# Self-attention output projection beside the score loop, reworked into row-tiled rounds over four PSUM banks

A Trainium2 kernel in Tile, reviewed for correctness before it was run.

## The reference

~~~python
import numpy as np
import jax
import jax.numpy as jnp
def _softmax(x, axis=-1):
    return jax.nn.softmax(x, axis=axis)
def _gelu(x):
    return jax.nn.gelu(x, approximate=True)
def _silu(x):
    return jax.nn.silu(x)
def _sigmoid(x):
    return jax.nn.sigmoid(x)
def _layernorm(x, axis=-1, eps=1e-05):
    m = jnp.mean(x, axis=axis, keepdims=True)
    v = jnp.var(x, axis=axis, keepdims=True)
    return (x - m) / jnp.sqrt(v + eps)
def _scatter_add(tgt, idx, src, axis=0):
    return tgt.at[idx].add(src)
def _segment_sum(src, seg, n):
    return jax.ops.segment_sum(src, seg, n)
kernel_name = 'mk_xattn_seq_d1_seqx_r4_c0a098'
def setup_inputs(seed: int=0):
    np.random.seed(seed)
    _w = jnp.asarray
    def _rec_inputs():
        import jax
        import jax.numpy as jnp
        _rk = jax.random.key(seed)
        x = 7.22e-05 + 1 * jax.random.normal(jax.random.fold_in(_rk, 1), (2, 1024, 256), jnp.float32)
        _lenS = 1024 - jax.random.randint(jax.random.fold_in(_rk, 7), (2,), 0, max(1, 1024 // 4) + 1, jnp.int32)
        _lenS2 = 154 - jax.random.randint(jax.random.fold_in(_rk, 8), (2,), 0, max(1, 154 // 4) + 1, jnp.int32)
        _ctx_768P = jax.random.normal(jax.random.fold_in(_rk, 11), (2, 16, 192), jnp.float32)
        _ctx_768c = jax.random.dirichlet(jax.random.fold_in(_rk, 511), 0.3 * jnp.ones((16,), jnp.float32), (2, 154))
        _ctx_768t = jnp.einsum('bsk,bkd->bsd', _ctx_768c, _ctx_768P)
        _ctx_768t = _ctx_768t * jax.lax.rsqrt(jnp.mean(jnp.square(_ctx_768t)) + 1e-12) * 0.953939
        ctx_768 = -0.00055796 + 0.999787 * (_ctx_768t + 0.3 * jax.random.normal(jax.random.fold_in(_rk, 611), (2, 154, 192), jnp.float32))
        return (x, ctx_768)
    x, ctx_768 = _rec_inputs()
    def _L0_xattn_setup():
        import jax, jax.numpy as jnp
        import numpy as np
        D_MODEL = 256
        D_COND = 192
        N_HEADS = 16
        D_HEAD = 64
        D_ATTN = N_HEADS * D_HEAD
        D_FF = 4 * D_MODEL
        def _layernorm(x, g, b, eps=1e-05):
            mu = jnp.mean(x, axis=-1, keepdims=True)
            var = jnp.var(x, axis=-1, keepdims=True)
            return (x - mu) * jax.lax.rsqrt(var + eps) * g + b
        def _attention(xq, xkv, wq, wk, wv, wo, bo):
            B, S, _ = xq.shape
            T = xkv.shape[1]
            q = (xq @ wq).reshape(B, S, N_HEADS, D_HEAD)
            k = (xkv @ wk).reshape(B, T, N_HEADS, D_HEAD)
            v = (xkv @ wv).reshape(B, T, N_HEADS, D_HEAD)
            scale = D_HEAD ** (-0.5)
            attn = jnp.einsum('bihd,bjhd->bhij', q, k) * scale
            attn = jax.nn.softmax(attn, axis=-1)
            out = jnp.einsum('bhij,bjhd->bihd', attn, v).reshape(B, S, D_ATTN)
            return out @ wo + bo
        key = jax.random.key(seed)
        ks = jax.random.split(key, 16)
        B, S, T = (8, 256, 64)
        n = jax.random.normal
        inp = {'x': n(ks[0], (B, S, D_MODEL), jnp.float32), 'cond_emb': n(ks[1], (B, T, D_COND), jnp.float32), 'ln1_g': jnp.ones((D_MODEL,), jnp.float32), 'ln1_b': jnp.zeros((D_MODEL,), jnp.float32), 'ln2_g': jnp.ones((D_MODEL,), jnp.float32), 'ln2_b': jnp.zeros((D_MODEL,), jnp.float32), 'ln3_g': jnp.ones((D_MODEL,), jnp.float32), 'ln3_b': jnp.zeros((D_MODEL,), jnp.float32), 'sa_wq': n(ks[2], (D_MODEL, D_ATTN), jnp.float32) * D_MODEL ** (-0.5), 'sa_wk': n(ks[3], (D_MODEL, D_ATTN), jnp.float32) * D_MODEL ** (-0.5), 'sa_wv': n(ks[4], (D_MODEL, D_ATTN), jnp.float32) * D_MODEL ** (-0.5), 'sa_wo': n(ks[5], (D_ATTN, D_MODEL), jnp.float32) * D_ATTN ** (-0.5), 'sa_bo': jnp.zeros((D_MODEL,), jnp.float32), 'ca_wq': n(ks[6], (D_MODEL, D_ATTN), jnp.float32) * D_MODEL ** (-0.5), 'ca_wk': n(ks[7], (D_COND, D_ATTN), jnp.float32) * D_COND ** (-0.5), 'ca_wv': n(ks[8], (D_COND, D_ATTN), jnp.float32) * D_COND ** (-0.5), 'ca_wo': n(ks[9], (D_ATTN, D_MODEL), jnp.float32) * D_ATTN ** (-0.5), 'ca_bo': jnp.zeros((D_MODEL,), jnp.float32), 'ff_w1': n(ks[10], (D_MODEL, 2 * D_FF), jnp.float32) * D_MODEL ** (-0.5), 'ff_b1': jnp.zeros((2 * D_FF,), jnp.float32), 'ff_w2': n(ks[11], (D_FF, D_MODEL), jnp.float32) * D_FF ** (-0.5), 'ff_b2': jnp.zeros((D_MODEL,), jnp.float32)}
        return inp
    _L0_xattn_all = _L0_xattn_setup()
    _L0_xattn_in = {k: v for k, v in _L0_xattn_all.items() if k in ('ln1_g', 'ln1_b', 'ln2_g', 'ln2_b', 'ln3_g', 'ln3_b', 'sa_wq', 'sa_wk', 'sa_wv', 'sa_wo', 'sa_bo', 'ca_wq', 'ca_wk', 'ca_wv', 'ca_wo', 'ca_bo', 'ff_w1', 'ff_b1', 'ff_w2', 'ff_b2')}
    del _L0_xattn_all
    return {'x': x, 'ctx_768': ctx_768, 'L0_xattn_ln1_g': _L0_xattn_in['ln1_g'], 'L0_xattn_ln1_b': _L0_xattn_in['ln1_b'], 'L0_xattn_ln2_g': _L0_xattn_in['ln2_g'], 'L0_xattn_ln2_b': _L0_xattn_in['ln2_b'], 'L0_xattn_ln3_g': _L0_xattn_in['ln3_g'], 'L0_xattn_ln3_b': _L0_xattn_in['ln3_b'], 'L0_xattn_sa_wq': _L0_xattn_in['sa_wq'], 'L0_xattn_sa_wk': _L0_xattn_in['sa_wk'], 'L0_xattn_sa_wv': _L0_xattn_in['sa_wv'], 'L0_xattn_sa_wo': _L0_xattn_in['sa_wo'], 'L0_xattn_sa_bo': _L0_xattn_in['sa_bo'], 'L0_xattn_ca_wq': _L0_xattn_in['ca_wq'], 'L0_xattn_ca_wk': _L0_xattn_in['ca_wk'], 'L0_xattn_ca_wv': _L0_xattn_in['ca_wv'], 'L0_xattn_ca_wo': _L0_xattn_in['ca_wo'], 'L0_xattn_ca_bo': _L0_xattn_in['ca_bo'], 'L0_xattn_ff_w1': _L0_xattn_in['ff_w1'], 'L0_xattn_ff_b1': _L0_xattn_in['ff_b1'], 'L0_xattn_ff_w2': _L0_xattn_in['ff_w2'], 'L0_xattn_ff_b2': _L0_xattn_in['ff_b2']}
def reference(x, ctx_768, L0_xattn_ln1_g, L0_xattn_ln1_b, L0_xattn_ln2_g, L0_xattn_ln2_b, L0_xattn_ln3_g, L0_xattn_ln3_b, L0_xattn_sa_wq, L0_xattn_sa_wk, L0_xattn_sa_wv, L0_xattn_sa_wo, L0_xattn_sa_bo, L0_xattn_ca_wq, L0_xattn_ca_wk, L0_xattn_ca_wv, L0_xattn_ca_wo, L0_xattn_ca_bo, L0_xattn_ff_w1, L0_xattn_ff_b1, L0_xattn_ff_w2, L0_xattn_ff_b2):
    import jax
    import jax.numpy as jnp
    def _L0_xattn_ref(x, cond_emb, ln1_g, ln1_b, ln2_g, ln2_b, ln3_g, ln3_b, sa_wq, sa_wk, sa_wv, sa_wo, sa_bo, ca_wq, ca_wk, ca_wv, ca_wo, ca_bo, ff_w1, ff_b1, ff_w2, ff_b2):
        import jax, jax.numpy as jnp
        import numpy as np
        D_MODEL = 256
        D_COND = 192
        N_HEADS = 16
        D_HEAD = 64
        D_ATTN = N_HEADS * D_HEAD
        D_FF = 4 * D_MODEL
        def _layernorm(x, g, b, eps=1e-05):
            mu = jnp.mean(x, axis=-1, keepdims=True)
            var = jnp.var(x, axis=-1, keepdims=True)
            return (x - mu) * jax.lax.rsqrt(var + eps) * g + b
        def _attention(xq, xkv, wq, wk, wv, wo, bo):
            B, S, _ = xq.shape
            T = xkv.shape[1]
            q = (xq @ wq).reshape(B, S, N_HEADS, D_HEAD)
            k = (xkv @ wk).reshape(B, T, N_HEADS, D_HEAD)
            v = (xkv @ wv).reshape(B, T, N_HEADS, D_HEAD)
            scale = D_HEAD ** (-0.5)
            attn = jnp.einsum('bihd,bjhd->bhij', q, k) * scale
            attn = jax.nn.softmax(attn, axis=-1)
            out = jnp.einsum('bhij,bjhd->bihd', attn, v).reshape(B, S, D_ATTN)
            return out @ wo + bo
        h = _layernorm(x, ln1_g, ln1_b)
        x = _attention(h, h, sa_wq, sa_wk, sa_wv, sa_wo, sa_bo) + x
        h = _layernorm(x, ln2_g, ln2_b)
        x = _attention(h, cond_emb, ca_wq, ca_wk, ca_wv, ca_wo, ca_bo) + x
        h = _layernorm(x, ln3_g, ln3_b)
        p = h @ ff_w1 + ff_b1
        a, gate = (p[..., :D_FF], p[..., D_FF:])
        h = a * jax.nn.gelu(gate, approximate=False) @ ff_w2 + ff_b2
        return h + x
    x = _L0_xattn_ref(x, ctx_768, L0_xattn_ln1_g, L0_xattn_ln1_b, L0_xattn_ln2_g, L0_xattn_ln2_b, L0_xattn_ln3_g, L0_xattn_ln3_b, L0_xattn_sa_wq, L0_xattn_sa_wk, L0_xattn_sa_wv, L0_xattn_sa_wo, L0_xattn_sa_bo, L0_xattn_ca_wq, L0_xattn_ca_wk, L0_xattn_ca_wv, L0_xattn_ca_wo, L0_xattn_ca_bo, L0_xattn_ff_w1, L0_xattn_ff_b1, L0_xattn_ff_w2, L0_xattn_ff_b2)
    return x
_drawn_inputs = setup_inputs
def setup_inputs(seed=0):
    import zlib
    import numpy as np
    out = dict(_drawn_inputs(seed))
    spreads = {'L0_xattn_ln1_g': (1.0, 0.2),
     'L0_xattn_ln1_b': (0.0, 0.1),
     'L0_xattn_ln2_g': (1.0, 0.2),
     'L0_xattn_ln2_b': (0.0, 0.33),
     'L0_xattn_ln3_g': (1.0, 0.2),
     'L0_xattn_ln3_b': (0.0, 0.1),
     'L0_xattn_sa_bo': (0.0, 0.1),
     'L0_xattn_ca_bo': (0.0, 0.1),
     'L0_xattn_ff_b1': (0.0, 0.1),
     'L0_xattn_ff_b2': (0.0, 0.1)}
    factors = {}
    for name, (base, spread) in spreads.items():
        noise = np.random.default_rng([zlib.crc32(name.encode()), seed]).standard_normal(out[name].shape)
        drawn = base * np.exp(spread * noise) if base else spread * noise
        out[name] = jnp.asarray(drawn.astype(out[name].dtype))
    for name, factor in factors.items():
        out[name] = (out[name] * factor).astype(out[name].dtype)
    return out
~~~

## The kernel before

This version passed the check below.

Parts that the change does not touch are left out, as marked.

~~~python
from contextlib import ExitStack
import concourse.bass as bass
import concourse.tile as tile
from concourse import mybir
from concourse.masks import make_identity
from concourse._compat import with_exitstack
F32 = mybir.dt.float32
AF = mybir.ActivationFunctionType
ALU = mybir.AluOpType
AX = mybir.AxisListType
P = 128
EPS = 1e-5
@with_exitstack
def tile_transformer_block(ctx: ExitStack, tc: tile.TileContext, a: dict, out: bass.AP):
    nc = tc.nc
    x, cond = a["x"], a["ctx_768"]
    w = {k[len("L0_xattn_"):]: v for k, v in a.items() if k.startswith("L0_xattn_")}
    B, S, D = x.shape
    T, DC = cond.shape[1:]
    DA = w["sa_wq"].shape[1]
    DF = w["ff_w2"].shape[0]
    DH = 64
    NPAIR = DA // (2 * DH)
    NQ = 4
    HP = NPAIR // NQ
    NT = S // P
    GT = 4
    NG = NT // GT
    NC = D // P
    HR = P // 2
    NH = D // HR
    CC = DC // 2
    KP = T // 2
    KB = 32
    NB = -(-T // KB)
    VC = 2 * P
    HB = 512
    QG = 2 * KB
    TP = NB * KB
    NM = P // QG
    QH = S // 2
    GH = QH // QG
    NK = HB // KB
    TG = HB // T
    NF = DF // P
    SH = GH // 2
    TF = 2
    LAG = SH // 2
    scale = DH ** -0.5
    const = ctx.enter_context(tc.tile_pool(name="const", bufs=1))
    one = ctx.enter_context(tc.tile_pool(name="one", bufs=1))
    wpool = ctx.enter_context(tc.tile_pool(name="w", bufs=1))
    p2 = ctx.enter_context(tc.tile_pool(name="p2", bufs=2))
    small = ctx.enter_context(tc.tile_pool(name="small", bufs=4))
    pt_ = ctx.enter_context(tc.tile_pool(name="pt", bufs=2))
    pp_ = ctx.enter_context(tc.tile_pool(name="pp", bufs=7))
    ps_m = ctx.enter_context(tc.tile_pool(name="ps_m", bufs=2, space=bass.MemoryType.PSUM))
    ps_o = ctx.enter_context(tc.tile_pool(name="ps_o", bufs=2, space=bass.MemoryType.PSUM))
    dram = ctx.enter_context(tc.tile_pool(name="dram", bufs=1, space=bass.MemoryType.DRAM))
    scored = ExitStack()
    ps_s = scored.enter_context(tc.tile_pool(name="ps_s", bufs=2, space=bass.MemoryType.PSUM))
    def mm_tile(name):
        return ps_m.tile([P, HB], F32, tag="mm", name=name)
    def sum_tile(name):
        return ps_o.tile([P, HB], F32, tag="po", name=name)
    xt = {
        (b, g): const.tile([P, GT, D], F32, tag=f"x{b}{g}", name=f"x{b}{g}")
# ... lines 68 to 78 left out
    cols = const.tile([P, n_rows], F32, tag="cols", name="cols")
# ... lines 80 to 86 left out
    rows = pp_.tile([n_rows - n_cols, P], F32, tag="P", name="rows")
# ... lines 88 to 97 left out
    def load_bias(n):
        bias[n] = one.tile([P, D], F32, tag="bias", name=n)
        nc.sync.dma_start(out=bias[n], in_=w[n].partition_broadcast(P))
    def load_rows(pool, tag, name, src, p, queue=nc.sync):
        c = src.shape[0] // p
        t = pool.tile([p, c, src.shape[1]], F32, tag=tag, name=name)
        queue.dma_start(out=t, in_=src.rearrange("(c p) f -> p c f", p=p))
        return t
    def load_slice(name, c0, n, p):
# ... lines 107 to 109 left out
        t = wpool.tile(
# ... lines 111 to 127 left out
    def load_out(kind, b, g):
        t = wo[kind, b, g] = p2.tile([P, HP, D], F32, tag="wo", name=f"{kind}_wo{b}_{g}")
# ... lines 130 to 140 left out
    for b in range(B):
        cn.append(pp_.tile([KP, 2, DC], F32, tag="P", name=f"cn{b}"))
        nc.sync.dma_start(out=cn[b], in_=cond[b].rearrange("(t p) d -> p t d", p=KP))
    load_bias("sa_bo")
    power = const.tile([P, 2], F32, tag="power", name="power")
    nc.gpsimd.memset(power, -0.5)
    ident = const.tile([P, P], F32, tag="ident", name="ident")
    make_identity(nc, ident)
    ctxT = const.tile([CC, 2, B * TP], F32, tag="ctxT", name="ctxT")
    nc.gpsimd.memset(ctxT, 0.0)
    kT = const.tile([P, NPAIR, B * TP], F32, tag="kT", name="kT")
# ... lines 152 to 171 left out
    ends = const.tile([P, DA // 2], F32, tag="ends", name="ends")
# ... lines 173 to 175 left out
    def norm_pieces(kind, b, first=False):
# ... lines 177 to 181 left out
        def stats(t):
            if t == 0:
                st["hT"] = hT[kind, b] = p2.tile(
                    [P, nh, NC * S // nh], F32, tag="hT", name=f"hT_{ln}_{b}")
            if t % 2 == 0:
                st["mv", t] = small.tile([P, 2, 2], F32, tag="mv", name=f"mv_{ln}_{b}_{t}")
            s6 = small.tile([P, 6], F32, tag="st", name=f"st_{ln}_{b}_{t}")
            nc.vector.bn_stats(s6, xt[b, order[t] // GT][:, order[t] % GT, :])
            nc.vector.bn_aggr(st["mv", t // 2 * 2][:, t % 2, :], s6)
        def deviation(t):
            mv = st["mv", t]
            var = small.tile([P, 2], F32, tag="var", name=f"var_{ln}_{b}_{t}")
# ... lines 194 to 196 left out
            rstd = small.tile([P, 2], F32, tag="rstd", name=f"rstd_{ln}_{b}_{t}")
            nc.gpsimd.tensor_tensor(rstd, var, power, ALU.pow)
            st["rstd", t] = rstd
        def normalize(t):
            rstd = st["rstd", t]
            off = small.tile([P, 2], F32, tag="off", name=f"off_{ln}_{b}_{t}")
# ... lines 203 to 206 left out
            xn = pool.tile([P, nh, 2, D // nh], F32, tag=tag, name=f"xn_{ln}_{b}_{t}")
# ... lines 208 to 251 left out
    def add_biases(kind, b):
        bo = {"sa": "sa_bo", "ca": "ca_bo", "ff": "ff_b2"}[kind]
        def add(t):
            xs = xt[b, t // GT][:, t % GT, :]
            nc.gpsimd.tensor_tensor(xs, xs, bias[bo], ALU.add)
# ... lines 257 to 259 left out
    def norm_beside(kind, b):
# ... lines 261 to 268 left out
        for k in range(NT // n + 3):
# ... lines 270 to 277 left out
            for fns in parts:
                if fns:
                    side.append(
                        (any(turns for _, turns in fns), needs, lambda fns=fns: step(fns)))
        if not narrow(kind, b):
            side.append((False, (), lambda: add_biases(kind, b)))
    def two_banks(name):
        return [mm_tile(f"{name}_{r}") for r in range(2)]
    def project_both(pq, wt, h, m, t0=0, n=S // 2, at=0):
        for c in range(NH):
            for f in range(0, P, m):
                for r in range(2):
                    own = slice(r * HR, (r + 1) * HR)
                    nc.tensor.matmul(
                        pq[r][f:f + m, at:at + n], lhsT=wt[own, c, f:f + m],
                        rhs=h[own, c, t0:t0 + n], start=(c == 0), stop=(c == NH - 1),
                        tile_position=(r * HR, f),
                    )
    def take_both(dst, pq, mul=None, t0=0, n=S // 2, shared=False):
        for r in range(2):
            k0, own = r * S // 2 + t0, pq[r][:, :n]
            if mul is not None:
                if shared and r:
                    nc.vector.tensor_scalar(
                        dst[:, k0:k0 + n], own, mul, 1.0, op0=ALU.mult, op1=ALU.mult)
                else:
# ... lines 304 to 307 left out
            if shared and r:
                nc.vector.tensor_copy(dk, own)
            else:
                nc.scalar.copy(dk, own)
    def project_self_values(v, pv, wt, h, i0, n, soon):
        for i in range(i0, i0 + n):
            for c in range(NH):
                for r in range(2):
                    own = slice(r * HR, (r + 1) * HR)
                    nc.tensor.matmul(
                        pv[r][:, i * P:(i + 1) * P], lhsT=h[own, c, i * P:(i + 1) * P],
                        rhs=wt[own, c, :], start=(c == 0), stop=(c == NH - 1),
                        tile_position=(r * HR, 0),
                    )
        def store():
            tiles = [slice(r * GT + i0, r * GT + i0 + n) for r in range(2)]
            for r in range(2):
                nc.scalar.copy(
                    v[:, tiles[r], 0, :],
                    pv[r][:, i0 * P:(i0 + n) * P].rearrange("p (t d) -> p t d", d=P))
            if i0 + n == GT:
                move()
        def other_half():
            nc.sync.dma_start(out=v[:QG, :, 1, :], in_=v[QG:, :, 0, :])
            nc.sync.dma_start(out=v[QG:, :, 1, :], in_=v[:QG, :, 0, :])
        def move():
            if soon:
                other_half()
            else:
                later.append(other_half)
        return store
    def costing(n, fn):
        fn.banks = n
        return fn
    def self_unit(b, pr):
        qk["sa", b, pr] = (
            p2.tile([P, S], F32, tag="QT", name=f"q_sa{b}_{pr}"),
            p2.tile([P, S], F32, tag="KT", name=f"k_sa{b}_{pr}"),
            pt_.tile([P, NT, 2, P], F32, tag="V", name=f"v_sa{b}_{pr}"),
        )
    def self_queries(b, pr, m=KB, t0=0):
        pq = two_banks(f"pq_sa{b}_{pr}")
        project_both(pq, wsl["sa", pr, "q"], hT["sa", b], m, t0, S // 2 - t0)
        return lambda: take_both(qk["sa", b, pr][0], pq, scale, t0, S // 2 - t0)
    def self_pieces(b, pr):
        def q():
# ... lines 354 to 359 left out
        return [costing(2, q), costing(2, k)] + value_pieces(b, pr, 1)
    def value_pieces(b, pr, parts, soon=True):
        n = GT // parts
        return [
            costing(2, lambda i=i: project_self_values(
                qk["sa", b, pr][2], two_banks(f"pv_sa{b}_{pr}_{i}"), wsl["sa", pr, "v"],
                hT["sa", b], i * n, n, soon))
            for i in range(parts)
        ]
    def out_piece(kind, b, g, t):
        o = oT[kind, b, g]
        py = spare["out"](f"py_{kind}{b}_{g}_{t}")
        for e in range(2):
            for i in range(HP):
                nc.tensor.matmul(
                    py[:, e * D:(e + 1) * D], lhsT=o[:, i, (t + e) * P:(t + e + 1) * P],
                    rhs=wo[kind, b, g][:, i, :], start=(i == 0), stop=(i == HP - 1),
                )
        xs = xt[b, t // GT][:, t % GT:t % GT + 2, :].rearrange("p t d -> p (t d)")
        def add():
            nc.vector.tensor_tensor(xs, py, xs, ALU.add)
            added.update((kind, b, g, t + e) for e in range(2))
        add.adds = True
        return add
    def out_order(kind):
        return [t for t in tile_order("ff" if kind == "ca" else "ca") if t % 2 == 0]
    def scores(u, q, k, g):
        sc = ps_s.tile([P, 2, HB], F32, tag="s", name=f"s_{u}")
        for a4 in range(4):
            a2, h = divmod(a4, 2)
            for j in range(2):
                r = slice(j * DH, (j + 1) * DH)
                c = g * QG + a2 * KB
                nc.tensor.matmul(
                    sc[a4 * KB:(a4 + 1) * KB, j, :], lhsT=q[r, c:c + KB],
                    rhs=k[r, h * HB:(h + 1) * HB], start=True, stop=True,
                    tile_position=(j * DH, a4 * KB),
                )
        return sc
    def maxima(sc, st, i):
        nc.vector.tensor_reduce(st[:, 0, 0, i, :], sc, AX.X, ALU.max, negate=True)
    def exponents(u, sc, st, i):
        pr = pp_.tile([P, 2, HB], F32, tag="P", name=f"p_{u}")
        for j in range(2):
            nc.scalar.activation(
                pr[:, j, :], sc[:, j, :], AF.Exp, bias=st[:, 0, 0, i, j:j + 1],
                accum_out=st[:, 0, 1, i, j:j + 1],
            )
        return pr
    def exchange(st, last=False):
        for a4 in range(4):
            o4 = a4 ^ 1
            (nc.scalar if last and a4 % 2 else nc.sync).dma_start(
                out=st[a4 * KB:(a4 + 1) * KB, 1], in_=st[o4 * KB:(o4 + 1) * KB, 0]
            )
    def differences(u, st):
        dd = small.tile([P, 2, 4], F32, tag="dd", name=f"dd_{u}")
        neg = st[:, :, 0].rearrange("p s i j -> p s (i j)")
        nc.gpsimd.tensor_tensor(dd, neg[:, ::-1, :], neg, ALU.subtract)
        nc.gpsimd.tensor_scalar(dd, dd, 0.0, 1.0, op0=ALU.min, op1=ALU.mult)
        return dd
    def denominators(u, st, dd):
        ee = small.tile([P, 2, 4], F32, tag="ee", name=f"ee_{u}")
        nc.scalar.activation(ee, dd, AF.Exp)
        zz = small.tile([P, 2, 4], F32, tag="zz", name=f"zz_{u}")
        nc.gpsimd.tensor_tensor(zz, ee, st[:, :, 1].rearrange("p s i j -> p s (i j)"), ALU.mult)
        den = small.tile([P, 4], F32, tag="den", name=f"den_{u}")
        nc.gpsimd.tensor_tensor(den, zz[:, 0, :], zz[:, 1, :], ALU.add)
        return ee, den
    def weigh(po, v, pT, t):
        for e in range(2):
            for a2 in range(2):
                r = slice(a2 * QG, (a2 + 1) * QG)
                n = 2 * t + (e ^ a2)
                for d in range(0, 2 * DH, KB):
                    nc.tensor.matmul(
                        po[a2][d:d + KB, :QH // 2],
                        lhsT=v[r, t, e, d:d + KB], rhs=pT[r, d // DH * NK + n, :],
                        start=(t == 0 and e == 0), stop=(t == NT - 1 and e == 1),
                        tile_position=(a2 * QG, d),
                    )
    work, outs = [], []
    side, lates = [], []
    stores, adds = [], []
    later, soon = [], []
    def run(piece):
        done = piece()
        if done is not None:
            (adds if getattr(done, "adds", False) else stores).append(done)
    def flush(queue):
        for fn in queue:
            fn()
        queue.clear()
    def run_work(n, n_side, bank=None, n_sum=0):
        while n > 0 and work:
            n -= work[0].banks
            run(work.pop(0))
        for _ in range(min(n_side, len(side))):
            needs_bank, needs, fn = side[0]
            if needs_bank and not bank and n <= 0 or not added.issuperset(needs):
                break
            if needs_bank and not bank:
                n -= 1
            spare["bank"] = bank or mm_tile
            run(fn)
            side.pop(0)
        for i in range(min(max(n, 0) + n_sum, len(outs))):
            spare["out"] = mm_tile if i < n else sum_tile
            run(outs.pop(0))
    def out_pieces(kind, b, half, tiles):
        outs.extend(lambda t=t: out_piece(kind, b, half, t) for t in tiles)
    units = [(b, pr) for b in range(B) for pr in range(NPAIR)]
    NU = len(units)
    SA = 2 * SH * NU
    slot, halves = {}, {}
    def reciprocals(p):
        v = slot[p]
        v["rd"] = small.tile([P, 4], F32, tag="rd", name=f"rd_{p}")
        nc.vector.reciprocal(v["rd"], v["den"])
    def weighted(p, i):
        v = slot[p]
        pr = v["members"][i]
        for j in range(2):
            c = 2 * i + j
# ... lines 484 to 487 left out
    def factors(p):
        v = slot[p]
        v["f"] = small.tile([P, 4], F32, tag="dd", name=f"f_{p}")
        nc.vector.tensor_tensor(v["f"], v["rd"], v["ee"][:, 0, :], ALU.mult)
    def weighted_beside(p, i):
        v = slot[p]
        pr = v["members"][i]
        for j in range(2):
            c = 2 * i + j
            nc.scalar.activation(pr[:, j, :], pr[:, j, :], AF.Copy, scale=v["f"][:, c:c + 1])
    def turn_group(p, i):
        if p < 0:
            return
        h, g = divmod(p, SH)
        if g == 0 and i == 0:
            halves[h] = pt_.tile([P, 2 * NK, QH // 2], F32, tag="pT", name=f"pT_{h}")
        c = (2 * g + i) * KB
        nc.vector.transpose(
            halves[h][:, :, c:c + KB],
            slot[p]["members"][i].rearrange("p j (n k) -> p (j n) k", k=KB)
        )
        if i == 1:
# ... lines 510 to 522 left out
    def self_values(h, part):
        b, pr = units[h // 2]
        if part == 0:
            halves[h, "po"] = [sum_tile(f"po_{h}_{a2}") for a2 in range(2)]
            if pr % HP == 0 and h % 2 == 0:
                oT["sa", b, pr // HP] = pt_.tile([P, HP, S], F32, tag="oT", name=f"o_sa{b}_{pr}")
        po = halves[h, "po"]
        for t in range(NT // 2 * part, NT // 2 * (part + 1)):
            weigh(po, qk["sa", b, pr][2], halves[h], t)
        if part == 0:
            return None
        dst = oT["sa", b, pr // HP][:, pr % HP, (h % 2) * QH:(h % 2 + 1) * QH]
        def store():
            for a2 in range(2):
                nc.scalar.copy(
                    dst.rearrange("p (g a i) -> p g a i", a=2, i=KB)[:, :, a2, :],
                    po[a2][:, :QH // 2].rearrange("p (g i) -> p g i", i=KB),
                )
        return store
    def self_first(p):
        b, pr = units[p // (2 * SH)]
        g = p % (2 * SH)
        q, k, _ = qk["sa", b, pr]
        st = small.tile([P, 2, 2, 2, 2], F32, tag="st8", name=f"st_{p}")
        sc = [scores(f"{p}_{i}", q, k, 2 * g + i) for i in range(2)]
        maxima(sc[0], st, 0)
        if p >= 2:
            reciprocals(p - 2)
        maxima(sc[1], st, 1)
        def then():
            members = [exponents(f"{p}_0", sc[0], st, 0)]
            softmax_steps(p)
            members.append(exponents(f"{p}_1", sc[1], st, 1))
            softmax_join(p - 1)
            exchange(st, p == SA - 1)
            slot[p] = {"st": st, "members": members}
            turn_group(p - 3, 1)
            if p >= 2:
                turn_group(p - 2, 0)
        return then
    held, kept = [], []
    def self_beside(ui):
        nxt = self_pieces(*units[ui + 1]) if ui + 1 < NU else cross_pieces(*units[0])
        if ui + 1 < NU:
            work.extend(nxt)
        else:
            work.extend(nxt[:1])
            held.extend(nxt[1:])
        if ui >= HP:
            ob, og = divmod((ui - HP) // HP, NQ)
            t0 = (ui % HP) * 2
            out_pieces("sa", ob, og, out_order("sa")[t0:t0 + 2])
        if ui == 1:
            norm_beside("sa", 1)
        if ui in (4, 6):
            add_biases("sa", (ui - 4) // 2)
        if ui == NPAIR + 1:
            norm_beside("ca", 0)
    def load_ahead(p):
        ui, n = divmod(p, 2 * SH)
        for what in "qkv":
            at = {"q": 2, "k": 3, "v": 2 * SH - 1}[what] + 3 * (ui == 0 and what != "v")
            if n != at or ui + 2 >= NU and what == "k":
                continue
            if ui + 2 < NU:
                load_weights("sa", units[ui + 2][1], what)
            elif ui + 2 == NU or what == "q":
                load_weights("ca", units[ui + 2 - NU][1], what)
        if p == SA - SH:
            load_weights("ca", units[2][1], "q")
        if n == 2 * SH - 2 and ui % HP == 1 and p < SA - 2:
            k = ui // HP
            load_out("sa", *divmod(k, NQ))
        if p == 3:
            load_keys(3, 3)
        if p == SH + 1:
            load_ends()
        if p == SA - SH - 6:
            load_keys(6, 2)
    CG = [(t, min(TG, NT - t)) for t in range(0, NT, TG)]
    CA = len(CG) * NU
    crossed, pTc = {}, {}
    def cross_queries(b, pr, m=P, bank=mm_tile, tag="QT"):
        q = qk["ca", b, pr] = p2.tile([P, S], F32, tag=tag, name=f"q_ca{b}_{pr}")
        pq = [bank(f"pq_ca{b}_{pr}_{r}") for r in range(2)]
        project_both(pq, wsl["ca", pr, "q"], hT["ca", b], m)
        return lambda: take_both(q, pq, scale)
    def load_keys(pr, n):
        t = load_rows(wpool, "ck", f"ca_wk_{pr}", w["ca_wk"][:, pr * P:(pr + n) * P], CC)
        for i in range(n):
            wsl["ca", pr + i, "k"] = t[:, :, i * P:(i + 1) * P]
    def context_keys(pr, bank):
        pk = bank(f"pk_{pr}")
        for c in range(2):
            nc.tensor.matmul(
                pk[:, :B * TP], lhsT=wsl["ca", pr, "k"][:, c, :], rhs=ctxT[:, c, :],
                start=(c == 0), stop=(c == 1),
            )
        return lambda: nc.scalar.copy(kT[:, pr, :], pk[:, :B * TP])
    def load_ends():
        t = pt_.tile([CC, 2, 2, DA // 2], F32, tag="oT", name="ca_wv_ends")
# ... lines 624 to 627 left out
    vd = {
        (b, pr): dram.tile([TP, VC], F32, name=f"vd{b}_{pr}")
        for b in range(B) for pr in range(0, NPAIR, 2)
    }
    def context_ends():
        pe = mm_tile("pe")
        for c in range(2):
            for b in range(B):
                for half in range(2):
                    r0 = (2 * b + half) * KB
                    nc.tensor.matmul(
                        pe[r0:r0 + KB, :], lhsT=ctxT[:, c, (b + 1) * TP - KB:(b + 1) * TP],
                        rhs=wsl["ends"][:, c, half, :], start=(c == 0), stop=(c == 1),
                        tile_position=(0, r0),
                    )
        def keep(b, pr):
            half, c0 = divmod(pr * P, DA // 2)
            last = (2 * b + half) * KB
            nc.sync.dma_start(out=vd[b, pr][P:, :], in_=ends[last:last + KB, c0:c0 + VC])
        def store():
            nc.scalar.copy(ends, pe)
            later.extend(
                lambda b=b, pr=pr: [keep(b, pr), keep(b, pr + 2)]
                for b in range(B) for pr in range(0, NPAIR, 4))
        return store
    def context_values(b, pr, bank=mm_tile):
        v = vs["ca", b, pr // 2] = pt_.tile([P, NB, VC], F32, tag="V", name=f"v_ca{b}_{pr}")
        pv = bank(f"pv_ca{b}_{pr}")
        for c in range(2):
            nc.tensor.matmul(
                pv[:, :VC], lhsT=ctxT[:, c, b * TP:b * TP + P],
                rhs=wsl["ca", pr, "v"][:, c, :], start=(c == 0), stop=(c == 1),
            )
        def store():
            own = one.tile([P, VC], F32, tag="own_v", name=f"own_v{b}_{pr}")
            nc.scalar.copy(own, pv[:, :VC])
            later.insert(0, lambda: nc.sync.dma_start(out=vd[b, pr][:P, :], in_=own))
            def back(a0):
# ... lines 666 to 677 left out
    def cross_first(c):
# ... lines 679 to 682 left out
        sc = ps_s.tile([P, 2, HB], F32, tag="s", name=f"sc_{c}")
# ... lines 684 to 690 left out
        neg = small.tile([P, 2, 4], F32, tag="zz", name=f"neg_{c}")
# ... lines 692 to 695 left out
        def then(between=None):
            pr_ = pp_.tile([P, 2, TG, NB * KB], F32, tag="P", name=f"p_{c}")
            nc.gpsimd.memset(pr_[:, :, :, T:], 0.0)
            den = small.tile([P, 2, TG], F32, tag="den", name=f"den_{c}")
# ... lines 700 to 707 left out
            def late():
                rden = small.tile([P, 2, TG], F32, tag="rden", name=f"rden_{c}")
# ... lines 710 to 729 left out
    def cross_values(ui, banks):
        b, pr = units[ui]
        v, v0 = vs["ca", b, pr // 2], pr % 2 * P
        if pr % HP == 0:
            oT["ca", b, pr // HP] = pt_.tile([P, HP, S], F32, tag="oT", name=f"o_ca{b}_{pr}")
# ... lines 735 to 745 left out
        dst = oT["ca", b, pr // HP][:, pr % HP, :].rearrange(
            "p (t a q) -> p t a q", a=P // KB, q=KB)
        def store(copy, first):
            for a4 in range(first, P // KB, 2):
                copy(dst[:, :, a4, :], po[a4][:, :NT * KB].rearrange("p (t q) -> p t q", q=KB))
# ... lines 751 to 762 left out
    NPR = B * 2
    BT = S // 4
    FU = NPR * NF
    wsum, wh, ub, psum, pools = {}, {}, {}, {}, {}
    def hold_gated():
        wf = pt_.tile([P, 2 * NK, QH // 2], F32, tag="pT", name="wf").rearrange("p a b -> p (a b)")
# ... lines 769 to 785 left out
    def part_tile(name):
        return pools["f"].tile([P, HB], F32, tag="f", name=name)
    def weight_sums(n):
        if n == 0:
            for i in (1, 2):
                wsum[i] = p2.tile([P, DF], F32, tag="KT", name=f"w1s{i}")
        if n == DF // (2 * P):
            wsum[4] = p2.tile([P, DF], F32, tag="QT", name="w1s4")
# ... lines 794 to 805 left out
    def token_sums(pair):
# ... lines 807 to 809 left out
        t = pp_.tile([P, 3, BT], F32, tag="P", name=f"hs{pair}")
# ... lines 811 to 828 left out
    def gate_first(n):
        pair, f = divmod(n, NF)
        if f == 0:
            one_u = pt_.tile([P, NF, BT], F32, tag="oT" if pair % 2 else "V", name=f"u{pair}_0")
# ... lines 833 to 835 left out
            else:
                other = pt_.tile([P, NF, BT], F32, tag="oT" if pair % 2 else "V", name=f"u{pair}_1")
            ub[pair] = (one_u, other)
        own = pp_.tile([P, 4, BT], F32, tag="P", name=f"own{n}")
# ... lines 840 to 881 left out
    def hold_sums():
        wx = pt_.tile([P, 2 * NK, QH // 2], F32, tag="pT", name="wx").rearrange("p a b -> p (a b)")
        n2 = NF // 2 * BT
        half["t"] = {
            i: wpool.tile([P, NF // 2, P], F32, tag=tag, name=f"w2s{i}", bufs=2 if tag == "wq" else 1)
# ... lines 887 to 905 left out
    def row_sums(pair, c):
        s = {i: own[:, c, :] for i, own in half["s"][pair % 2].items()}
        (a11, a12), (a21, a22) = ([ub[pair][j][:, 2 * c + e, :] for e in range(2)] for j in range(2))
        tt = nc.gpsimd.tensor_tensor
        tt(s[5], a21, a22, ALU.add)
        tt(s[6], s[5], a11, ALU.subtract)
        tt(s[3], a12, s[6], ALU.subtract)
        tt(a21, a11, a21, ALU.subtract)
    def partial(pair, i, m):
        if m == 1:
            bank = mm_tile if pair == NPR - 1 and i else sum_tile
            summed[pair, i] = [bank(f"pf{pair}_{i}_{r}") for r in range(2)]
        into, own = summed[pair, i]
        at = {2: 0, 3: 1, 4: 2, 5: 3}.get(m)
        region = own[:, (m != 1) * P:][:, :P] if at is None else into[:, at * P:(at + 1) * P]
        token = slice(i * P, (i + 1) * P)
        for c in range(NF // 2):
            lhs = {
# ... lines 924 to 927 left out
            rhs = half["t"][m][:, c, :] if rhs is None else quarter(*rhs)[:, c, :]
            nc.tensor.matmul(
                region, lhsT=lhs, rhs=rhs, start=(c == 0 and m != 7), stop=(c == NF // 2 - 1),
                skip_group_check=True)
        if m in (2, 4, 5):
            return None
        b, g = divmod(pair, NG)
        xs = xt[b, g].rearrange("p (j i) (d k) -> p i j d k", i=TF, k=P)[:, i]
        def plus(x, y):
            nc.vector.tensor_tensor(x, y, x, ALU.add)
        def send(j, queue):
            t = 2 * TF * pair % NT + j * TF + i
            queue.dma_start(out=out[b, t * P:(t + 1) * P, :], in_=xt[b, g][:, j * TF + i, :])
        def store():
            if m == 1:
                plus(xs, region.unsqueeze(1).unsqueeze(1).broadcast_to([P, 2, 2, P]))
            elif m == 6:
                plus(xs[:, 0, 1], region)
            elif m == 3:
                plus(xs, into.rearrange("p (j d k) -> p j d k", j=2, d=2))
                plus(xs[:, 0, 1], into[:, 3 * P:4 * P])
                send(0, nc.sync)
            else:
                plus(xs[:, 1], region.unsqueeze(1).broadcast_to([P, 2, P]))
                send(1, nc.scalar if pair == NPR - 1 and i else nc.sync)
        return store
    def sum_slot():
        return partial(*sums.pop(0))
    with tc.manual_schedule():
        stats, deviation, normalize, turn = norm_pieces("sa", 0, True)
        spare["bank"] = sum_tile
        def emit(*pieces):
            for piece in pieces:
                run(piece)
            flush(stores)
        self_unit(*units[0])
        own = [ps_s.tile([P, 2, HB], F32, tag="s", name=f"first_{r}") for r in range(2)]
        banks = {"q": [own[r][:, 0, :] for r in range(2)], "k": [own[r][:, 1, :] for r in range(2)]}
        def part(what, i):
            at = banks[what] if i < 2 else banks["k2"]
            project_both(at, wsl["sa", 0, what], hT["sa", 0], P, i * P, P, i % 2 * P)
        def take(what, i):
            at = banks[what] if i < 2 else banks["k2"]
            take_both(qk["sa", 0, 0]["qk".index(what)], at, scale if what == "q" else None,
                      i * P, 2 * P, shared=True)
        for _ in range(27):
            nc.tensor.transpose(own[0][:, 1, :P], ident, ident)
        emit(stats[0], stats[1], deviation[0])
        emit(stats[2], stats[3], normalize[0], deviation[1], stats[4], normalize[1])
# ... lines 977 to 989 left out
        banks["k2"] = two_banks("first_k")
        part("k", 2)
        copies()
        take("q", 0)
        take("k", 0)
        part("k", 3)
        take("k", 2)
        load_keys(0, 3)
        ahead = load_ahead_parts()
        ahead[0] = lambda: load_weights("sa", units[1][1], "k")
        ahead[1] = lambda: load_weights("sa", units[1][1], "q")
        side.append((True, (), lambda: together(*(lambda b=b: turn_context(b) for b in range(B)))))
        side.append((True, (), lambda: context_keys(0, sum_tile)))
        side.append((True, (), lambda: together(*(
            lambda pr=pr: context_keys(pr, sum_tile) for pr in (1, 2)))))
        side.append((True, (), turn_rows))
        work.append(costing(2, lambda: self_queries(*units[0], P, 2 * P)))
        work.extend(value_pieces(*units[0], 2, False))
        for p in range(SA):
            if p % (2 * SH) == 0:
                self_beside(p // (2 * SH))
            if p == SA - SH:
                work.extend(held)
                held.clear()
            then = self_first(p)
            flush(stores)
            then()
            if adds:
                adds.pop(0)()
            flush(kept)
            ui, n = divmod(p, 2 * SH)
            if later and (p < 4 or n in (2, 4, 6) and p < SA - 2):
                later.pop(0)()
            if p in ahead:
                ahead[p]()
            load_ahead(p)
            if p < 2 * SH - 1 or p % SH in (1, 2):
                run_work(2 if p < SA - SH else 1, n > SH or p < SH, sum_tile)
                if p == LAG:
                    load_weights("sa", units[1][1], "v")
                if p == 3 * SH + 2:
                    run(context_ends)
                elif p == SH + 2:
                    run(lambda: together(*(
                        lambda pr=pr: context_keys(pr, sum_tile) for pr in (3, 4))))
                    flush(stores)
                elif p == SA - 2:
                    run(lambda: context_values(*units[0]))
                    for pr in (6, 7):
                        run(lambda: context_keys(pr, sum_tile))
                    flush(stores)
            else:
                if p == SH + 3:
                    kept.append(context_keys(5, mm_tile))
                run(lambda: self_values(p // SH - 1 - (p % SH == 0), int(p % SH == 0)))
        for c in range(CA):
            if c == 0:
                pTc["ring"] = pt_.tile(
                    [P, 2 * NK, QH // 2], F32, tag="pT", name="pT_ca"
                ).rearrange("p a b -> p (a b)")[:, :3 * 2 * NB * NT * KB].rearrange(
                    "p (u n j q) -> p u n j q", u=3, n=NB, j=2)
            if c == SH:
                out_pieces("sa", B - 1, NQ - 1, out_order("sa"))
                w1, w2, parts = hold_gated()
                add_biases("ca", 0)
                others = later[:] + [lambda: None] * (len(parts) - len(later))
                later[:] = [fn for pair in zip(parts, others) for fn in pair] + others[len(parts):]
            ui, n = divmod(c, len(CG))
            nxt = units[ui + 1] if ui + 1 < NU else None
            if n == 0:
                cross_beside(ui)
            elif n == 1 and 1 <= ui < NU - 2:
                load_weights("ca", units[ui + 2][1], "q")
            elif n == 2 and nxt and ui:
                load_weights("ca", nxt[1], "v")
            flush(adds)
            between = None
            if c < 2:
                if c == 0:
                    turn_group(SA - 3, 1)
                reciprocals(SA + c - 2)
                factors(SA + c - 2)
            then = cross_first(c)
            if c < 2:
                weighted(SA + c - 2, 0)
                weighted_beside(SA + c - 2, 1)
                if c == 0:
                    slot[SA - 1]["dd"] = differences(SA - 1, slot[SA - 1]["st"])
                    between = lambda: softmax_join(SA - 1)
            flush(stores)
            flush(lates)
            if n == 0 and ui > 1:
                own, between = cross_values(ui - 2, [mm_tile] * 2 + [sum_tile] * 2)
                lates.append(then(between))
                own()
            else:
                lates.append(then(between))
            if c < 2:
                turn_group(SA + c - 2, 0)
                turn_group(SA + c - 2, 1)
            cross_drain(c)
            if c == 0:
                run(lambda: self_values(2 * NU - 2, 1))
            elif c == 1:
                run(lambda: cross_queries(*units[2]))
            elif c in (2, 3):
                run(lambda: self_values(2 * NU - 1, c - 2))
            elif n == 0:
                run_work(0, 1)
            elif n == 1:
                spare["turned"] = True
                if ui == 1 or not nxt:
                    run_work(2, 0)
# ... lines 1103 to 1105 left out
            else:
                run_work(0, 0, n_sum=1)
                flush(adds)
                if ui and ui % 2 == 0:
                    run(lambda: context_values(*units[ui]))
                run_work(0, 1, mm_tile)
                flush(stores)
                if ui > 1:
                    run_work(0, 0, n_sum=1)
                if ui and ui % HP == 0:
                    load_out("ca", *divmod(ui // HP - 1, NQ))
            if c == 0:
                load_out("sa", B - 1, NQ - 1)
            for _ in range(min(2, len(later))):
                later.pop(0)()
            if c == CA - 16:
                weighted = [fn for n in range(4) for fn in weight_sums(n)]
            if CA - 16 <= c < CA - 4:
                weighted.pop(0)()
            elif c >= CA - 3:
                for n in {CA - 3: (4,), CA - 2: (5, 6), CA - 1: (7,)}[c]:
# ... lines 1127 to 1131 left out
        pools["f"] = ctx.enter_context(
            tc.tile_pool(name="ps_f", bufs=4, space=bass.MemoryType.PSUM))
# ... lines 1134 to 1177 left out
_INS = [
# ... lines 1179 to 1185 left out
def kernel(**inputs):
# ... lines 1187 to 1191 left out
    for name in _INS:
        v = _np.ascontiguousarray(inputs[name])
        arrays[f"in_{name}_dram"] = v
        args[name] = nc.dram_tensor(
# ... lines 1196 to 1198 left out
    out = nc.dram_tensor("out_0_dram", shape, F32, kind="ExternalOutput").ap()
# ... lines 1200 to 1204 left out
~~~

## The change

The self-attention output projection is split by contraction half, so that both 64-row halves of the PE array work at once on two token tiles in two banks. A second pass swaps the halves, and each bank then receives the other half of its sum. A one-element ScalarE read stands between the passes so that two row tiles never write one bank at the same time. Four token tiles per unit go through the two `po` and two `mm` banks. The first pair is added to the residual in the same step and the other two tiles in the next two steps.

~~~diff
--- before.py
+++ after.py
@@ -380,8 +380,35 @@
             nc.vector.tensor_tensor(xs, py, xs, ALU.add)
             added.update((kind, b, g, t + e) for e in range(2))
         add.adds = True
         return add
+    def out_rounds(b, g, tiles):
+        o = oT["sa", b, g]
+        py = [bank(f"pr{b}_{g}_{t}") for bank, t in zip([sum_tile] * 2 + [mm_tile] * 2, tiles)]
+        def cross(pair, swapped):
+            for i in range(HP):
+                for f in range(0, P, KB):
+                    for r in (1, 0):
+                        at = 2 * pair + (r ^ swapped)
+                        own, t0 = slice(r * HR, (r + 1) * HR), tiles[at] * P + f
+                        nc.tensor.matmul(
+                            py[at][f:f + KB, :D], lhsT=o[own, i, t0:t0 + KB],
+                            rhs=wo["sa", b, g][own, i, :],
+                            start=swapped == 0 and i == 0, stop=swapped == 1 and i == HP - 1,
+                            tile_position=(r * HR, f), skip_group_check=True)
+        def second(pair):
+            seen = small.tile([1, 1], F32, tag="seen", name=f"seen{b}_{g}_{tiles[2 * pair]}", bufs=1)
+            nc.scalar.copy(seen, py[2 * pair][:1, :1])
+            cross(pair, 1)
+        def add(at):
+            t = tiles[at]
+            xs = xt[b, t // GT][:, t % GT, :]
+            nc.vector.tensor_tensor(xs, py[at][:, :D], xs, ALU.add)
+            added.add(("sa", b, g, t))
+        for pair in range(2):
+            cross(pair, 0)
+        second(0)
+        return [lambda: second(1)], [lambda at=at: add(at) for at in range(4)]
     def out_order(kind):
         return [t for t in tile_order("ff" if kind == "ca" else "ca") if t % 2 == 0]
     def scores(u, q, k, g):
         sc = ps_s.tile([P, 2, HB], F32, tag="s", name=f"s_{u}")
@@ -397,11 +424,13 @@
                 )
         return sc
     def maxima(sc, st, i):
         nc.vector.tensor_reduce(st[:, 0, 0, i, :], sc, AX.X, ALU.max, negate=True)
-    def exponents(u, sc, st, i):
+    def exponents(u, sc, st, i, between=()):
         pr = pp_.tile([P, 2, HB], F32, tag="P", name=f"p_{u}")
         for j in range(2):
+            for fn in between if j else ():
+                fn()
             nc.scalar.activation(
                 pr[:, j, :], sc[:, j, :], AF.Exp, bias=st[:, 0, 0, i, j:j + 1],
                 accum_out=st[:, 0, 1, i, j:j + 1],
             )
@@ -548,20 +577,22 @@
         maxima(sc[0], st, 0)
         if p >= 2:
             reciprocals(p - 2)
         maxima(sc[1], st, 1)
-        def then():
-            members = [exponents(f"{p}_0", sc[0], st, 0)]
+        def then(between, taken):
+            members = [exponents(f"{p}_0", sc[0], st, 0, between)]
             softmax_steps(p)
             members.append(exponents(f"{p}_1", sc[1], st, 1))
             softmax_join(p - 1)
             exchange(st, p == SA - 1)
             slot[p] = {"st": st, "members": members}
             turn_group(p - 3, 1)
+            for fn in taken:
+                fn()
             if p >= 2:
                 turn_group(p - 2, 0)
         return then
-    held, kept = [], []
+    held, kept, rounds = [], [], []
     def self_beside(ui):
         nxt = self_pieces(*units[ui + 1]) if ui + 1 < NU else cross_pieces(*units[0])
         if ui + 1 < NU:
             work.extend(nxt)
@@ -570,9 +601,9 @@
             held.extend(nxt[1:])
         if ui >= HP:
             ob, og = divmod((ui - HP) // HP, NQ)
             t0 = (ui % HP) * 2
-            out_pieces("sa", ob, og, out_order("sa")[t0:t0 + 2])
+            rounds.append((ob, og, [t + e for t in out_order("sa")[t0:t0 + 2] for e in range(2)]))
         if ui == 1:
             norm_beside("sa", 1)
         if ui in (4, 6):
             add_biases("sa", (ui - 4) // 2)
@@ -1010,22 +1041,28 @@
                 self_beside(p // (2 * SH))
             if p == SA - SH:
                 work.extend(held)
                 held.clear()
+            ui, n = divmod(p, 2 * SH)
             then = self_first(p)
             flush(stores)
-            then()
+            between, taken = (), ()
+            if rounds and n == (2 if ui == NU - 1 else 2 * SH - 2):
+                between, taken = out_rounds(*rounds.pop(0))
+            then(between, taken[:2])
             if adds:
                 adds.pop(0)()
+            adds.extend(taken[2:])
             flush(kept)
-            ui, n = divmod(p, 2 * SH)
             if later and (p < 4 or n in (2, 4, 6) and p < SA - 2):
                 later.pop(0)()
             if p in ahead:
                 ahead[p]()
             load_ahead(p)
             if p < 2 * SH - 1 or p % SH in (1, 2):
                 run_work(2 if p < SA - SH else 1, n > SH or p < SH, sum_tile)
+                if n == SH + 1:
+                    stores.reverse()
                 if p == LAG:
                     load_weights("sa", units[1][1], "v")
                 if p == 3 * SH + 2:
                     run(context_ends)
~~~

## The check

The check is the build for the chip, then a run in the instruction-level simulator with its race detector on. The run must end, and the outputs must be finite and agree with the reference within bounds. The ways it can end:

A. it passes
B. a data race: two accesses to the same memory (SBUF, PSUM or DRAM) that nothing orders, a PSUM bank conflict among them
C. a semaphore race: a wait that different increments can meet, or an increment or clear that is not ordered with a wait and can change what the wait sees
D. deadlock or hang: instructions wait on each other for ever, whether the build finds the cycle, the simulator stops, or the run times out
E. NaN or inf turns up in an output or on the way
F. wrong values: finite, but they differ from the reference by more than the check allows
G. a read of memory that was never written or still holds another tile's data, or an access out of bounds
H. the build refuses the kernel: no space, an operand or instruction that the hardware rules do not allow, or a check of the builder such as low-precision accumulation
I. the chip stops the program with an error

## The review, before the run

Constants: SH=4, so a unit has eight steps; NU=16, SA=128, HP=2, HR=64, KB=32, D=256.

**Row tiles on one bank (least trusted).** The skill's page "PSUM — Partial Sum Buffer" says two row tiles writing one bank and quadrant together collide. In `cross(pair, 0)`, row half 0 writes `py[2*pair]` and half 1 writes `py[2*pair+1]`; `cross(pair, 1)` exchanges them. Only `nc.scalar.copy(seen, py[2 * pair][:1, :1])` separates the passes.

- It reads one element in quadrant 0. With dependencies by exact region it would wait only for the `f=0` matmul, leaving `f=32..96` unordered. PSUM dependencies are kept per bank within a tensor, so it waits for the last write to that bank.
- `for r in (1, 0)` makes the last matmul of the pass the one into `py[2*pair]`. The skill's page "TensorE: Matmul & The Clock Gate" says matmuls complete in program order, so the wait also covers `py[2*pair+1]`. `scores` already relies on this, since one reader waits for both banks.
- The first matmul of the swapped pass (r=1) writes `py[2*pair]`, the bank just read. PE therefore waits for the copy there, and everything behind it follows in order.
- `cross(1, 0)` touches only the other two banks.

**Accumulation.** `start` falls at swapped=0, i=0, once per 32-partition quadrant per bank, and M=32 keeps the clear inside that quadrant. Each tile gets both halves for i=0,1: four matmuls per quadrant. The mid-group read is synchronised and `skip_group_check=True` is on every matmul. The element read has been written.

**`po` slots (two).** At n=6, `self_values` for the preceding half was stored by the flush at n=5. The n=5 side piece is stored by `flush(stores)` at n=6, before `out_rounds`. `taken[:2]` frees both banks inside `then`, before `run_work(..., sum_tile)` at n=6 and `self_values` at n=7. For ui=15 the round runs at n=2, where no side piece ran at n=1 (`n > SH` is false), and `self_values` next starts at n=3.

**`mm` slots (two).** The work pieces take n=1, 2 and 5, and the n=5 values are stored by the flush at n=6. `py[2]` and `py[3]` are held until the `adds.pop(0)()` at n=7 and at the next n=0. Nothing takes `mm` in between: work is empty at n=6, `outs` is no longer filled in this loop, and the next queries come at n=1. `context_ends` (p=14) and `context_keys(5, mm_tile)` (p=7) precede the first round at p=22. For ui=15 the adds come at p=123 and 124, and `held` work starts at p=125.

**Cycles.** PE waits for two copies. The second sits behind the first exponential, which needs only `maxima` of scores already issued. The DVE adds wait for PE work issued earlier. Every wait points backwards in program order.

**Inputs.** For ui=2 the group's last `oT` store is flushed at p=21 and the round is at p=22; ui=14 gives 117 and 118. `wo` is loaded a unit ahead with two buffers, and its reuse distance is unchanged.

**Coverage.** Each unit takes two even tiles and their successors, so two units cover eight. `added` receives the same keys no later than before, so side pieces cannot stall.

**`stores.reverse()`.** The value store and the side store write different tiles, so their order is free.

**Shapes.** lhsT [64,32], rhs [64,256], out [32,256] at `(r * HR, f)`: the tile geometry `self_queries` already uses. The sum is only reordered in fp32.

**Space.** `seen` adds one tiny slot to a nearly full SBUF. It is never read, and its reuse is ordered on ScalarE.

Residual doubts are the one-element read as a bank-wide fence, and a simulator objection to reading an unfinished group.

A 78%, B 9%, C 1%, D 4%, E 1%, F 2%, G 1%, H 3%, I 1%

Forecast: A

## The result

The version passed the check. It also gave the right result on a Trainium2 chip.

## An earlier try

An earlier version of this change failed with a data race:

~~~text
PsumBankConflict: PSUM bank conflict (core 0): PE WRITE(pr0_0_1_2437) and the earlier PE WRITE(pr0_0_1_2437) both use PSUM bank 3, partitions 0-31, and nothing orders them: the earlier instruction is PE instruction #1338 and engine PE is only synchronized with PE instructions through #1312. PSUM collision: two Tensor Engine matmuls from different row tiles (stationary operands at SBUF partitions 64 and 0, tiling mode 64x32) write the same PSUM bank quadrant (partitions 0-31 and 0-31) without ordering. The PE array runs different row tiles of one tiling mode concurrently; on trn2 this is NRT error 1004 (PSUM_COLLISION) at 4 or more fp32 columns per matmul and silently wrong sums at 1-2 columns. Order the two with a semaphore wait, or put them on different banks. (neuron-cc's scheduler fences such pairs, in a pass concourse does not run; Tile serializes the accesses to each PSUM bank.)
Prior Instruction I-2449 :  PE Matmult out=[dt.float32@pr0_0_1_2437_set:[[512, 32], [1, 256]]] in=[dt.float32@sa_wo0_0_1659_set+33024:[[512, 64], [1, 256]], dt.float32@o_sa0_0_929_set+132224:[[2048, 64], [1, 32]]] start_tensor_calc=False stop_tensor_calc=False tile_size=(64, 32) tile_position=(64, 0) 
[cut]
~~~

From that version to this one:

~~~diff
--- before.py
+++ after.py
@@ -378,54 +378,64 @@
         xs = xt[b, t // GT][:, t % GT:t % GT + 2, :].rearrange("p t d -> p (t d)")
         def add():
             nc.vector.tensor_tensor(xs, py, xs, ALU.add)
             added.update((kind, b, g, t + e) for e in range(2))
         add.adds = True
         return add
     def out_rounds(b, g, tiles):
         o = oT["sa", b, g]
         py = [bank(f"pr{b}_{g}_{t}") for bank, t in zip([sum_tile] * 2 + [mm_tile] * 2, tiles)]
-        for n, places in enumerate(((0, 1), (2, 3), (1, 0), (3, 2))):
+        def cross(pair, swapped):
             for i in range(HP):
                 for f in range(0, P, KB):
-                    for r, at in enumerate(places):
+                    for r in (1, 0):
+                        at = 2 * pair + (r ^ swapped)
                         own, t0 = slice(r * HR, (r + 1) * HR), tiles[at] * P + f
                         nc.tensor.matmul(
                             py[at][f:f + KB, :D], lhsT=o[own, i, t0:t0 + KB],
-                            rhs=wo["sa", b, g][own, i, :], start=(n < 2 and i == 0),
-                            stop=(n > 1 and i == HP - 1), tile_position=(r * HR, f),
-                            skip_group_check=True)
+                            rhs=wo["sa", b, g][own, i, :],
+                            start=swapped == 0 and i == 0, stop=swapped == 1 and i == HP - 1,
+                            tile_position=(r * HR, f), skip_group_check=True)
+        def second(pair):
+            seen = small.tile([1, 1], F32, tag="seen", name=f"seen{b}_{g}_{tiles[2 * pair]}", bufs=1)
+            nc.scalar.copy(seen, py[2 * pair][:1, :1])
+            cross(pair, 1)
         def add(at):
             t = tiles[at]
             xs = xt[b, t // GT][:, t % GT, :]
             nc.vector.tensor_tensor(xs, py[at][:, :D], xs, ALU.add)
             added.add(("sa", b, g, t))
-        return [lambda at=at: add(at) for at in range(4)]
+        for pair in range(2):
+            cross(pair, 0)
+        second(0)
+        return [lambda: second(1)], [lambda at=at: add(at) for at in range(4)]
     def out_order(kind):
         return [t for t in tile_order("ff" if kind == "ca" else "ca") if t % 2 == 0]
     def scores(u, q, k, g):
         sc = ps_s.tile([P, 2, HB], F32, tag="s", name=f"s_{u}")
         for a4 in range(4):
             a2, h = divmod(a4, 2)
             for j in range(2):
                 r = slice(j * DH, (j + 1) * DH)
                 c = g * QG + a2 * KB
                 nc.tensor.matmul(
                     sc[a4 * KB:(a4 + 1) * KB, j, :], lhsT=q[r, c:c + KB],
                     rhs=k[r, h * HB:(h + 1) * HB], start=True, stop=True,
                     tile_position=(j * DH, a4 * KB),
                 )
         return sc
     def maxima(sc, st, i):
         nc.vector.tensor_reduce(st[:, 0, 0, i, :], sc, AX.X, ALU.max, negate=True)
-    def exponents(u, sc, st, i):
+    def exponents(u, sc, st, i, between=()):
         pr = pp_.tile([P, 2, HB], F32, tag="P", name=f"p_{u}")
         for j in range(2):
+            for fn in between if j else ():
+                fn()
             nc.scalar.activation(
                 pr[:, j, :], sc[:, j, :], AF.Exp, bias=st[:, 0, 0, i, j:j + 1],
                 accum_out=st[:, 0, 1, i, j:j + 1],
             )
         return pr
     def exchange(st, last=False):
         for a4 in range(4):
             o4 = a4 ^ 1
             (nc.scalar if last and a4 % 2 else nc.sync).dma_start(
@@ -562,27 +572,28 @@
         b, pr = units[p // (2 * SH)]
         g = p % (2 * SH)
         q, k, _ = qk["sa", b, pr]
         st = small.tile([P, 2, 2, 2, 2], F32, tag="st8", name=f"st_{p}")
         sc = [scores(f"{p}_{i}", q, k, 2 * g + i) for i in range(2)]
         maxima(sc[0], st, 0)
         if p >= 2:
             reciprocals(p - 2)
         maxima(sc[1], st, 1)
-        def then(between):
-            members = [exponents(f"{p}_0", sc[0], st, 0)]
+        def then(between, taken):
+            members = [exponents(f"{p}_0", sc[0], st, 0, between)]
             softmax_steps(p)
             members.append(exponents(f"{p}_1", sc[1], st, 1))
             softmax_join(p - 1)
             exchange(st, p == SA - 1)
             slot[p] = {"st": st, "members": members}
             turn_group(p - 3, 1)
-            flush(between)
+            for fn in taken:
+                fn()
             if p >= 2:
                 turn_group(p - 2, 0)
         return then
     held, kept, rounds = [], [], []
     def self_beside(ui):
         nxt = self_pieces(*units[ui + 1]) if ui + 1 < NU else cross_pieces(*units[0])
         if ui + 1 < NU:
             work.extend(nxt)
         else:
@@ -1028,22 +1039,22 @@
         for p in range(SA):
             if p % (2 * SH) == 0:
                 self_beside(p // (2 * SH))
             if p == SA - SH:
                 work.extend(held)
                 held.clear()
             ui, n = divmod(p, 2 * SH)
             then = self_first(p)
             flush(stores)
-            taken = []
+            between, taken = (), ()
             if rounds and n == (2 if ui == NU - 1 else 2 * SH - 2):
-                taken = out_rounds(*rounds.pop(0))
-            then(taken[:2])
+                between, taken = out_rounds(*rounds.pop(0))
+            then(between, taken[:2])
             if adds:
                 adds.pop(0)()
             adds.extend(taken[2:])
             flush(kept)
             if later and (p < 4 or n in (2, 4, 6) and p < SA - 2):
                 later.pop(0)()
             if p in ahead:
                 ahead[p]()
             load_ahead(p)
~~~

## Why

**Two row halves on one bank.** In the swapped pass a row half writes the bank that the other half wrote in the first pass. The earlier try left this to program order, and the simulator refused it.

- Its prior matmul has `tile_position=(64, 0)`, the weight offset 33024 (64·512 + 256, so i=1) and `stop_tensor_calc=False`, which would be true at i=1 of a swapped round. That makes it r=1, f=0, i=1 of an unswapped round.
- The later write has its stationary operand at partition 0 and uses the same bank and quadrant, so it is r=0 of the swapped round.
- A whole round on the other pair (2·4·2 = 16 matmuls) is written between the two rounds. The tool still found PE "only synchronized with PE instructions through #1312", before #1338. Distance in the PE queue was no order, and no wait ordered the two PE writes.

**The fence.** `nc.scalar.copy(seen, py[2 * pair][:1, :1])` turns the PE-to-PE pair into two cross-engine dependencies. The copy waits for the PE writes to its bank, and the next PE write to that bank waits for the copy.

If the copy waits for the whole bank, one element is enough because of how the two passes meet.

- `for r in (1, 0)` with `at = 2 * pair + (r ^ swapped)` ends the first pass on r=0, which writes `py[2 * pair]`. The swapped pass begins with r=1, which writes `py[2 * pair]` again.
- The pair's last write before the fence and its first write after it therefore both fall on the bank that is read.
- `py[2 * pair + 1]` is not read by the copy. Its last write comes earlier in PE order, and matmuls complete in program order, so the same wait covers it.

With `r` running 0, 1, the first swapped matmul would write `py[2 * pair + 1]`, which the copy does not touch. The last first-pass write would also go there, after the write that the copy waits for. The earlier collision would then be open again (not run).

**Accumulation.** `start=swapped == 0 and i == 0` is true once per bank and quadrant. The output has 32 partitions, so a clear stays in its own quadrant. The swapped pass adds to partial sums. With `start` true there as well, half of the contraction would be lost (not run).

**Slots.** At n=6 the value store from n=5 runs in `flush(stores)`, before `out_rounds`. `taken[:2]` reads the two `sum_tile` banks inside `then`, before `run_work` asks for one. `adds.extend(taken[2:])` stands after the pop of that step, so the two `mm_tile` banks are read at n=7 and at the next n=0. The next queries take `mm_tile` at n=1. Leaving all four adds to the one pop per step would have made PE ask at n=7 for a second `sum_tile` bank whose reader came later in the code (not run).

**No cycle.** The copy of `second(0)` stands before the exponentials of its step and waits for matmuls already written. The copy of `second(1)` stands after one `activation`, whose `maxima` are already written.

**Not settled.** The fence, the order of `r` and the place of `second(1)` changed together, so no run separates them. No printed wait shows whether the copy waits by bank or by a narrower rule. The pass shows that the result is ordered, `f=32..96` included.

## On a chip

The change also gave the right result on a Trainium2 chip. The skill's page on PSUM says that row-tile collisions end in error 1004 or in silently wrong sums, and the page on TensorE says that matmuls complete in program order, which the fence uses for the bank it does not read. A simulator pass alone leaves that timing open, and one right result does not show every timing.

## The review in hindsight

The forecast was right, and the place named as least trusted is exactly where the earlier try had failed. The deciding step was tracing both ends of the passes: "the last matmul of the pass the one into `py[2*pair]`", and the first swapped matmul (r=1) on the bank just read. Together with program-order completion this covers the bank that is not read.

The slot counts for `po` and `mm`, including the last unit with its round at n=2, agree with the code.

One statement has no support in what is printed: that `seen` goes into "a nearly full SBUF". No total is shown. It did not bear on the forecast.

## What to carry to other kernels

When matmuls of different row tiles of one tiling mode write one PSUM bank and quadrant, check for a wait or an explicit drain between them. Order in the PE queue, even with a whole round of other matmuls between, was reported as a collision. A small read by another engine served as that wait here. Check that, among the writes to the banks concerned, the last before the read and the first after it fall on the bank that is read, and that the dependencies made by the read cover the whole bank and not just the element. Check the loop order at both ends of the passes, and that the accumulation start is not set again after the read.
